# A change to a kernel

A Trainium2 kernel in raw Bass. Each change is traced through the code before it is run; then its result is given, and at the end why.

## The inputs

From the reference program:

~~~python
kernel_name = 'mk_recurrent_d2_jaxref_r8_7e1c09'
~~~

The reference program's inputs, by name, type and shape:

~~~text
L0_attn_x: float32 [8, 512, 128]
L0_attn_wq: float32 [128, 128]
L0_attn_wk: float32 [128, 128]
L0_attn_wv: float32 [128, 128]
L0_attn_wo: float32 [128, 128]
L0_ffn_positions: int32 [128]
L0_ffn_theta: float32 [32]
L0_ffn_gamma1: float32 [128]
L0_ffn_gamma2: float32 [128]
L0_ffn_q_w: float32 [128, 1024]
L0_ffn_q_b: float32 [1024]
L0_ffn_k_w: float32 [128, 1024]
L0_ffn_k_b: float32 [1024]
L0_ffn_v_w: float32 [128, 1024]
L0_ffn_v_b: float32 [1024]
L0_ffn_o_w: float32 [1024, 128]
L0_ffn_o_b: float32 [128]
L0_ffn_router_w: float32 [128, 31]
L0_ffn_router_b: float32 [31]
L0_ffn_sh_w1: float32 [128, 128]
L0_ffn_sh_b1: float32 [128]
L0_ffn_sh_w2: float32 [128, 128]
L0_ffn_sh_b2: float32 [128]
L0_ffn_re_w1: float32 [31, 128, 128]
L0_ffn_re_b1: float32 [31, 128]
L0_ffn_re_w2: float32 [31, 128, 128]
L0_ffn_re_b2: float32 [31, 128]
L1_attn_q_w: float32 [128, 128]
L1_attn_k_w: float32 [128, 128]
L1_attn_v_w: float32 [128, 128]
L1_attn_b_w: float32 [4, 128]
L1_attn_q_cw: float32 [128, 4]
L1_attn_k_cw: float32 [128, 4]
L1_attn_v_cw: float32 [128, 4]
L1_attn_fir_short_w: float32 [4, 32, 5]
L1_attn_fir_long_w: float32 [4, 32, 64]
L1_attn_mlp1_w: float32 [128, 144]
L1_attn_mlp1_b: float32 [128]
L1_attn_mlp2_w: float32 [4, 128]
L1_attn_mlp2_b: float32 [4]
L1_attn_logit_temp: float32 [1]
L1_attn_conv_res_logit: float32 [4]
L1_attn_norm_w: float32 [32]
L1_attn_o_w: float32 [128, 128]
L1_ffn_gate_W: float32 [8, 128]
L1_ffn_W_gate: float32 [8, 512, 128]
L1_ffn_W_up: float32 [8, 512, 128]
L1_ffn_W_down: float32 [8, 128, 512]
~~~

## The kernel

This version passes the check below. Parts that the changes do not touch are left out, as marked.

~~~python
from contextlib import ExitStack
import concourse.bass as bass
from concourse import mybir
import numpy as np
F32 = mybir.dt.float32
BF16 = mybir.dt.bfloat16
ALU = mybir.AluOpType
ACT = mybir.ActivationFunctionType
AX = mybir.AxisListType
P = 128
B, S = 8, 512
NB = S // P
NT = B * NB
# ... lines 14 to 23 left out
HL, CH, KC, KF, KL = 4, 32, 4, 5, 64
# ... lines 25 to 31 left out
        self.eng, self.sem, self.n = eng, sem, 0
    def restart(self):
        self.eng.sem_clear(self.sem)
        self.n = 0
# ... lines 36 to 49 left out
def after(eng, sem, count):
    if not isinstance(count, int) or count > 0:
        eng.wait_ge(sem, count)
def bc(ap, n, axis=1):
    u = ap.unsqueeze(axis)
    shape = list(u.shape)
    shape[axis] = n
    return u.to_broadcast(shape)
def prepare(nc, d, st):
    with ExitStack() as ctx:
        sb = lambda name, shape, dt=F32: ctx.enter_context(nc.sbuf_tensor("p_" + name, shape, dt))
        ps = [ctx.enter_context(nc.psum_tensor(f"prep_ps{i}", [P, 512], F32)) for i in range(7)]
        sem = Signals(nc, ctx, "p_")
# ... lines 63 to 65 left out
        sq = sb("sq", [P, NB, P])
# ... lines 67 to 96 left out
        consts_in, x_in = sem("consts_in"), [sem("x_in0"), sem("x_in1")]
# ... lines 98 to 102 left out
        mid_ready, low_ready, stores = sem("mid_ready"), sem("low_ready"), sem("stores")
# ... lines 104 to 200 left out
            def products(b):
                for i in range(2):
                    v.wait_ge(qk_done, 2 * b + i + 1)
                    v.wait_ge(rot_ready, 2 * b + i)
                    nc.vector.tensor_tensor(t1[i][:, :], ps[2 + 2 * i][:, :], c0[:, :], ALU.mult)
                    nc.vector.tensor_tensor(t2[i][:, :], ps[3 + 2 * i][:, :], s0[:, :], ALU.mult).then_inc(prod_ready, 1)
# ... lines 207 to 231 left out
            def roots(b):
                a.wait_ge(var_ready, b + 1)
                nc.scalar.activation(sd[:, :], var[:, :], ACT.Sqrt).then_inc(sd_ready, 1)
                a.wait_ge(xn_ready, b + 1)
                for t in range(NB):
                    last = nc.scalar.activation(sq[:, t, :], xn[:, t, :], ACT.Square, accum_out=ssq[:, t:t + 1])
                last.then_inc(ssq_ready, 1)
                a.wait_ge(ms_ready, b + 1)
                nc.scalar.activation(rms[:, :], ms[:, :], ACT.Sqrt).then_inc(rms_ready, 1)
# ... lines 241 to 271 left out
                    last = nc.tensor.transpose(ps[0][:, t * P:(t + 1) * P], xn[:, t, :], st["ident"][:, :])
# ... lines 273 to 288 left out
                    last = nc.tensor.transpose(ps[1][:, t * P:(t + 1) * P], xf[:, t, :], st["ident"][:, :])
# ... lines 290 to 309 left out
        sb = lambda name, shape, dt=F32: ctx.enter_context(nc.sbuf_tensor("a0_" + name, shape, dt))
        ps = lambda name, shape, dt=F32: ctx.enter_context(nc.psum_tensor("a0_" + name, shape, dt))
        sem = Signals(nc, ctx, "a0_")
# ... lines 313 to 437 left out
                    last = nc.tensor.transpose(Y[:, t * P:(t + 1) * P], oT[q % 2][:, t * P:(t + 1) * P], st["ident"][:, :])
# ... lines 439 to 540 left out
    sb = lambda name, shape, dt=F32: ctx.enter_context(nc.sbuf_tensor(name, shape, dt))
    return {
        "ident": sb("ident", [P, P]), "identb": sb("identb", [P, P], BF16),
# ... lines 544 to 553 left out
        sb = lambda name, shape, dt=F32: ctx.enter_context(nc.sbuf_tensor("a1_" + name, shape, dt))
        ps = lambda name, shape: ctx.enter_context(nc.psum_tensor("a1_" + name, shape, F32))
        sem = Signals(nc, ctx, "a1_")
# ... lines 557 to 565 left out
        qT, kT = two("qT", [P, S]), two("kT", [P, S])
# ... lines 567 to 601 left out
            def project(n, c):
                b, k = n // NPAIR, n % NPAIR
                if c == 0:
                    pe.wait_ge(w_in[k], 16)
                    pe.wait_ge(xT_in[b % 2], 16 * (b // 2) + 16)
                    if n == 1:
                        pe.wait_ge(v_ready, NB)
                    elif n == 2:
                        pe.wait_ge(qk_read, 4)
                    elif n > 2:
                        pe.wait_ge(v_ready, min(NB + n - 2, 2 * B * NB))
                        pe.wait_ge(qk_read, 2 * n)
                else:
                    pe.wait_ge(qk_read, 2 * n + 1)
                nc.tensor.matmul(X[:, :], w[:, k, c * P:(c + 1) * P], xT[b % 2][:, :], start=True, stop=True)\
                    .then_inc(qk_done, 1)
# ... lines 618 to 653 left out
                            last = nc.tensor.transpose(pt_ps[:, h, at], p[g % 4][:, h, at], st["ident"][:, :])
# ... lines 655 to 677 left out
                    last = nc.tensor.transpose(Y[:, t * P:(t + 1) * P], oT[:, t * P:(t + 1) * P], st["ident"][:, :])
# ... lines 679 to 805 left out
            def keep(g):
                n = g // 3
                a.wait_ge(pT_done, g + 1)
                after(a, ctx_done, n - 1)
                for i, c in BLOCKS[g % 3]:
                    last = nc.scalar.copy(e[n % 2][:, :, 0:i + 1, i * P:(i + 1) * P],
                                          pt_ps[:, :, c:c + width(i)].rearrange("p h (j q) -> p h j q", q=P))
                last.then_inc(e_ready, 1)
# ... lines 814 to 836 left out
def route(nc, d, st, x):
    G = 2 * NB
    rounds = NT // G
    with ExitStack() as ctx:
        sb = lambda name, shape, dt=F32: ctx.enter_context(nc.sbuf_tensor("r_" + name, shape, dt))
        sem = Signals(nc, ctx, "r_")
# ... lines 843 to 845 left out
        bank = lambda banks, t: banks[t // NB][:, t % NB * P:(t % NB + 1) * P]
        sq = sb("sq", [P, G, P])
# ... lines 848 to 860 left out
        consts_in, stores, dve = sem("consts_in"), sem("stores"), sem("dve_steps")
# ... lines 862 to 961 left out
                    last = nc.tensor.transpose(bank(anT_ps, t), an[:, t, :], st["ident"][:, :])
# ... lines 963 to 973 left out
                    last = nc.tensor.transpose(bank(gT_ps, t)[0:NE, :], gates[:, t, :], st["ident"][:, :])
                last.then_inc(gT_done, 1)
def experts(nc, d, st, x):
# ... lines 977 to 979 left out
    with ExitStack() as ctx:
        sb = lambda name, shape, dt=F32: ctx.enter_context(nc.sbuf_tensor("x_" + name, shape, dt))
        sem = Signals(nc, ctx, "x_")
# ... lines 983 to 994 left out
        consts_in, stores = x["consts_in"], sem("stores")
# ... lines 996 to 1020 left out
        def _(sp):
            def load(r):
                for q in range(2):
                    for dst, name in ((anT, "anT"), (g3T, "g3T"), (gT, "gT")):
                        sp.dma_start(dst[r % 2][q][:, :], d[name][r * 2 + q, :, :]).then_inc(seq_in[r % 2][q], 16)
            load(0)
            load(1)
            for r in range(B // 2):
                for q in range(2):
                    sp.wait_ge(y_ready, r * 2 + (q + 1))
                    sp.dma_start(d["yT"][r * 2 + q, :, :], y[q][:, :]).then_inc(stores, 16)
                if r + 2 < B // 2:
                    load(r + 2)
            sp.wait_ge(stores, 16 * B)
        @block.tensor
        def _(pe):
            pe.wait_ge(consts_in, 48)
# ... lines 1038 to 1072 left out
        def _(a):
            a.wait_ge(consts_in, 48)
# ... lines 1075 to 1086 left out
        def _(v):
            v.wait_ge(consts_in, 48)
# ... lines 1089 to 1101 left out
def join0(nc, d, st):
    with ExitStack() as ctx:
        sb = lambda name, shape, dt=F32: ctx.enter_context(nc.sbuf_tensor("j_" + name, shape, dt))
        sem = Signals(nc, ctx, "j_")
# ... lines 1106 to 1117 left out
        x_ready, var_ready, sd_ready, hs_ready, hT_ready = (sem(n) for n in
                                                            ("x_ready", "var_ready", "sd_ready", "hs_ready", "hT_ready"))
        dve, kept, hs_stored = sem("dve_steps"), sem("kept"), sem("hs_stored")
# ... lines 1121 to 1129 left out
        def _(gp):
            with gp.Fori(0, B) as b:
                gp.wait_ge(cT_done, b)
                nc.gpsimd.tensor_copy(cs[:, :, :], st["ctx0"][:, bass.ds(b * NB, NB), :]).then_inc(cs_ready, 1)
        @block.tensor
        def _(pe):
            pe.wait_ge(w_in, 16)
            with pe.Fori(0, B) as b:
# ... lines 1138 to 1140 left out
                    last = nc.tensor.transpose(y_ps[:, k * P:(k + 1) * P], yT[:, k * P:(k + 1) * P], st["ident"][:, :])
# ... lines 1142 to 1145 left out
                    last = nc.tensor.transpose(cT_ps[:, k * P:(k + 1) * P], cs[:, k, :], st["ident"][:, :])
# ... lines 1147 to 1154 left out
                pe.wait_ge(hT_ready, b)
                for k in range(NB):
                    last = nc.tensor.transpose(hT_ps[:, k * P:(k + 1) * P], hs[:, k, :], st["ident"][:, :])
                last.then_inc(hT_done, 1)
        @block.vector
        def _(v):
            step = Chain(v, dve)
            with v.Fori(0, B) as b:
                step.restart()
                at = st["acc"][:, bass.ds(b * NB, NB), :]
                tiles = lambda ap: ap.rearrange("p (t d) -> p t d", d=P)
                v.wait_ge(y_done, b + 1)
                v.wait_ge(g_ready, b)
                nc.vector.tensor_tensor(f[:, :, :], tiles(y_ps[:, :]), at, ALU.add).then_inc(f_ready, 1)
                v.wait_ge(g_ready, b + 1)
                v.wait_ge(s_done, b + 1)
                step(nc.vector.tensor_tensor(t[:, :, :], tiles(s_ps[:, :]), g[:, :, :], ALU.mult))
                v.wait_ge(tile_in, b * 32 + 32)
                v.wait_ge(kept, b)
# ... lines 1174 to 1191 left out
        def _(a):
            with a.Fori(0, B) as b:
                a.wait_ge(cT_done, b + 1)
                a.wait_ge(s_done, b)
                nc.scalar.copy(cT[:, :], cT_ps[:, :]).then_inc(cT_ready, 1)
                a.wait_ge(f_ready, b + 1)
                a.wait_ge(x_ready, b)
                nc.scalar.activation(g[:, :, :], f[:, :, :], ACT.Silu).then_inc(g_ready, 1)
                a.wait_ge(x_ready, b + 1)
                nc.scalar.copy(st["acc"][:, bass.ds(b * NB, NB), :], x1[:, :, :]).then_inc(kept, 1)
                a.wait_ge(var_ready, b + 1)
                nc.scalar.activation(sd[:, :], var[:, :], ACT.Sqrt).then_inc(sd_ready, 1)
                a.wait_ge(hs_ready, b + 1)
                nc.scalar.dma_start(d["hs"][b, :, :].rearrange("(t p) d -> p t d", p=P), hs[:, :, :]).then_inc(hs_stored, 16)
                a.wait_ge(hT_done, b + 1)
                nc.scalar.copy(st["hsT"][:, bass.ds(b * S, S)], hT_ps[:, :]).then_inc(hT_ready, 1)
            a.wait_ge(hs_stored, 16 * B)
def project1(nc, d, st):
    with ExitStack() as ctx:
# ... lines 1211 to 1396 stand in the diff
    with ExitStack() as ctx:
        sb = lambda name, shape, dt=F32: ctx.enter_context(nc.sbuf_tensor("l_" + name, shape, dt))
        sem = Signals(nc, ctx, "l_")
        ps = [ctx.enter_context(nc.psum_tensor(f"l_ps{i}", [P, 512], F32)) for i in range(2)]
        flip = sb("flip", [P, P])
        back = sb("back", [P, B * (NB + 1), P])
        cuts = B * (NB + 1) * P // 512
        piece = lambda ap, i: ap[:, i * 4:(i + 1) * 4, :].rearrange("p t c -> p (t c)")
        band = [sb(f"band{i}", [P, per, P + KL]) for i in range(2)]
        m, inv, prod = (sb(name, [P, NB, CH, CH]) for name in ("m", "inv", "prod"))
# ... lines 1407 to 1409 left out
        m_in, stored, dve, inv_ready = sem("m_in"), sem("stored"), sem("dve_steps"), sem("inv_ready")
        taps = bass.AP(d["fir_long"].tensor, 0, [[per * 3 * P, n], [1, P], [3 * P, per], [1, P + KL]])
        block = ctx.enter_context(nc.Block())
        @block.sync
        def _(sp):
            sp.dma_start(flip[:, :], d["flip"]).then_inc(flip_in, 16)
            sp.dma_start(m[:, :, :, :], d["m"].rearrange("b h t c i j -> (b h t) c i j")).then_inc(m_in, 16)
            for s in range(2):
                sp.dma_start(band[s][:, :, :], taps[s, :, :, :]).then_inc(band_in[s], 16)
            with sp.Fori(1, n // 2) as i:
                for s in range(2):
                    sp.wait_ge(done, i * 2 + (s - 1))
                    sp.dma_start(band[s][:, :, :], taps[i * 2 + s, :, :, :]).then_inc(band_in[s], 16)
# ... lines 1423 to 1426 left out
        def _(pe):
            pe.wait_ge(flip_in, 16)
            for i in range(cuts):
                if i >= 2:
                    pe.wait_ge(back_ready, i - 1)
                nc.tensor.matmul(ps[i % 2][:, :], flip[:, :], piece(st["vd"], i), start=True, stop=True).then_inc(back_done, 1)
            pe.wait_ge(back_ready, cuts)
            tiles = back[:, :, :].rearrange("p (b t) c -> p b t c", t=NB + 1)
            with pe.Fori(0, n // 2) as i:
                for s in range(2):
                    pe.wait_ge(band_in[s], i * 16 + 16)
                    pe.wait_ge(ready, i * 2)
                    for k in range(per):
                        c = i * (2 * per) + (s * per + k)
                        out = ps[s][:, k * NT:(k + 1) * NT]
                        nc.tensor.matmul(out, band[s][:, k, 0:P], tiles[:, :, 1:NB + 1, c], start=True, stop=False,
                                         skip_group_check=True)
                        last = nc.tensor.matmul(out[0:KL, :], band[s][:, k, P:P + KL], tiles[:, :, 0:NB, c],
# ... lines 1445 to 1447 left out
        def _(a):
            for i in range(cuts):
                a.wait_ge(back_done, i + 1)
                nc.scalar.copy(piece(back, i), ps[i % 2][:, :]).then_inc(back_ready, 1)
            with a.Fori(0, n // 2) as i:
                for s in range(2):
                    a.wait_ge(done, i * 2 + (s + 1))
                    nc.scalar.copy(st["long"][:, :, bass.ds(i * (2 * per) + s * per, per)],
                                   ps[s][:, 0:per * NT].rearrange("p (c t) -> p t c", t=NT)).then_inc(ready, 1)
# ... lines 1457 to 1470 left out
def scan(nc, d, st):
    with ExitStack() as ctx:
        sb = lambda name, shape, dt=F32: ctx.enter_context(nc.sbuf_tensor("c_" + name, shape, dt))
        sem = Signals(nc, ctx, "c_")
        ps = [ctx.enter_context(nc.psum_tensor(f"c_ps{i}", [P, 512], F32)) for i in range(8)]
        A, WS, DS, OUT = ps[0:2], ps[2:4], ps[4:6], ps[6:8]
        inv = sb("inv", [P, B * HL, P])
        kn, kb, vb = (sb(n, [P, B, P]) for n in ("kn", "kb", "vb"))
        qT, kT = sb("qT", [P, B, P]), sb("kT", [P, B, P])
# ... lines 1480 to 1482 left out
        mask = sb("mask", [P, P])
        hmask = sb("hmask", [P, P])
        zeros = sb("zeros", [1, 512], BF16)
        consts_in, zero = sem("consts_in"), sem("zero")
# ... lines 1487 to 1493 left out
        def _(sp):
            sp.dma_start(mask[:, :], d["mask_a"]).then_inc(consts_in, 16)
            sp.dma_start(hmask[:, :], d["mask_h"]).then_inc(consts_in, 16)
            sp.wait_ge(zero, 1)
            with sp.Fori(0, NB) as t:
                sp.wait_ge(w_done, t)
                for c in range(NB):
                    cc = slice(c * CH, (c + 1) * CH)
                    sp.dma_start(inv[cc, :, cc], d["t"][:, :, t, c, :, :].rearrange("b h m j -> m (b h) j"))\
                        .then_inc(uw_in, 16)
                for i, dst in ((2, vb), (1, kb)):
                    sp.dma_start(dst[:, :, :], d["tok"][i, :, t, :, :].rearrange("b p c -> p b c")).then_inc(uw_in, 16)
# ... lines 1506 to 1509 left out
                sp.dma_start(kn[:, :, :], d["tok"][0, :, t, :, :].rearrange("b p c -> p b c")).then_inc(qk_in, 16)
        @block.gpsimd
        def _(gp):
            nc.gpsimd.memset(zeros[:, :], 0.0)
            nc.gpsimd.memset(state_[:, :, :], 0.0)
            nc.gpsimd.memset(inv[:, :, :], 0.0).then_inc(zero, 1)
        @block.tensor
        def _(pe):
            pe.wait_ge(zero, 1)
            def clear(banks):
                for bank in banks:
                    nc.tensor.matmul(bank[:, :], zeros[0:1, 0:P], zeros[0:1, :], start=True, stop=False,
                                     skip_group_check=True)
            clear(DS)
            with pe.Fori(0, NB) as t:
                pe.wait_ge(uw_in, t * (6 * 16) + 6 * 16)
                pe.wait_ge(at_ready, t * HL * 2)
                for b in range(B):
                    for h in range(HL):
                        hh = slice(h * CH, (h + 1) * CH)
# ... lines 1530 to 1534 left out
                for b in range(B):
                    for h in range(HL):
                        hh = slice(h * CH, (h + 1) * CH)
# ... lines 1538 to 1543 left out
                for k in range(HL * 2):
                    h, s = k // 2, k % 2
                    hh = slice(h * CH, (h + 1) * CH)
# ... lines 1547 to 1554 left out
                for c in range(NB):
                    cc = slice(c * CH, (c + 1) * CH)
# ... lines 1557 to 1565 left out
                    for b in range(B):
                        last = nc.tensor.matmul(DS[b // half][:, (b % half) * P:(b % half + 1) * P],
                                                kn[cc, b, :], ua[cc, b, :], start=False, stop=False,
                                                skip_group_check=True)
                    last.then_inc(ds_done, 1)
                pe.wait_ge(at_ready, t * (HL * 2) + HL * 2)
                for b in range(B):
                    for h in range(HL):
                        hh = slice(h * CH, (h + 1) * CH)
# ... lines 1575 to 1579 left out
        def _(v):
            v.wait_ge(consts_in, 32)
            v.wait_ge(zero, 1)
            seqs = lambda bank: bank[:, :].rearrange("p (b c) -> p b c", c=P)
            with v.Fori(0, NB) as t:
# ... lines 1585 to 1590 left out
                for c in range(NB):
                    cc = slice(c * CH, (c + 1) * CH)
# ... lines 1593 to 1604 left out
        def _(a):
            seqs = lambda bank: bank[:, :].rearrange("p (b c) -> p b c", c=P)
            with a.Fori(0, NB) as t:
# ... lines 1608 to 1618 left out
                for s in range(2):
                    tiles = st["delta"][:, :, :].rearrange("p (b t) c -> p b t c", t=NB)
                    last = nc.scalar.copy(tiles[:, s * half:(s + 1) * half, t, :], seqs(OUT[s]))
                last.then_inc(out_ready, 1)
def gate1(nc, d, st):
    G = NB * HL
    with ExitStack() as ctx:
        sb = lambda name, shape, dt=F32: ctx.enter_context(nc.sbuf_tensor("g_" + name, shape, dt))
        sem = Signals(nc, ctx, "g_")
        ps = [ctx.enter_context(nc.psum_tensor(f"g_ps{i}", [P, 512], F32)) for i in range(8)]
# ... lines 1629 to 1637 left out
        dev, sq, dsq = (sb(n, [P, 4, S]) for n in ("dev", "sq", "dsq"))
# ... lines 1639 to 1647 left out
        consts_in, zero, dve, act = sem("consts_in"), sem("zero"), sem("dve_steps"), sem("act_steps")
        temp0_ready, temp1_ready, temp2_ready = sem("temp0"), sem("temp1"), sem("temp2")
        x_ready, dev_ready, sq_ready, l2_ready = sem("x_ready"), sem("dev_ready"), sem("sq_ready"), sem("l2_ready")
        sum_ready, stat_ready, statT_done, statT_ready = (sem(n) for n in ("sum_ready", "stat_ready", "statT_done", "statT_ready"))
        h_done, h_ready, z_part, z_ready, ez_ready = (sem(n) for n in ("h_done", "h_ready", "z_part", "z_ready", "ez_ready"))
        o_ready, osq_ready, ms_ready, rt_ready, on_ready = (sem(n) for n in ("o_ready", "osq_ready", "ms_ready", "rt_ready", "on_ready"))
# ... lines 1654 to 1675 left out
                nc.gpsimd.tensor_copy(hT[:, :], st["hsT"][:, bass.ds(b * S, S)]).then_inc(x_ready, 1)
# ... lines 1677 to 1682 left out
        def _(v):
# ... lines 1684 to 1692 left out
            def sequence(b, x):
# ... lines 1694 to 1733 left out
                for i in range(4):
                    dst = o if i == 0 else mix
# ... lines 1736 to 1828 left out
                    last = nc.tensor.transpose(ps[5][:, t * P:(t + 1) * P], on[:, t * P:(t + 1) * P], st["ident"][:, :])
# ... lines 1830 to 1839 left out
def sinkhorn(nc, d, st):
    FOLD = 5
    with ExitStack() as ctx:
        sb = lambda name, shape, dt=F32: ctx.enter_context(nc.sbuf_tensor("k_" + name, shape, dt))
        sem = Signals(nc, ctx, "k_")
        lg_ps, t_ps, m_ps, s_ps = (ctx.enter_context(nc.psum_tensor("k_" + n, [P, 512], F32))
# ... lines 1846 to 1851 left out
        both = sb("both", [P, NT, NE2], BF16)
# ... lines 1853 to 1855 left out
        tiles, owner, passed = sb("tiles", [1, TILES1]), sb("owner", [1, TILES1]), sb("passed", [1, TILES1, NE2])
# ... lines 1857 to 1863 left out
        consts_in, lg_done, zero, dve = sem("consts_in"), sem("lg_done"), sem("zero"), sem("dve_steps")
# ... lines 1865 to 1874 left out
            sp.dma_start(tiles[:, :], d["tiles"]).then_inc(consts_in, 16)
# ... lines 1876 to 1885 left out
                last = nc.tensor.matmul(lg_ps[:, t * NE2:(t + 1) * NE2], st["hsT"][:, t * P:(t + 1) * P], w[:, :],
                                        start=True, stop=True)
# ... lines 1888 to 1891 left out
                nc.tensor.transpose(t_ps[0:NE2, 0:P], cm[:, :], st["ident"][:, :]).then_inc(cmT_done, 1)
                pe.wait_ge(topb_ready, i + 1)
                nc.tensor.matmul(m_ps[:, 0:NE2], topb[:, :], st["ident"][0:NE2, 0:NE2], start=True, stop=True)\
# ... lines 1895 to 1906 left out
        def _(v):
# ... lines 1908 to 1977 left out
            for i, s in enumerate((1, 2, 4)):
                src, dst = ends[i % 2], ends[1 - i % 2]
# ... lines 1980 to 2007 left out
def experts1(nc, d, st):
# ... lines 2009 to 2011 left out
    with ExitStack() as ctx:
        sb = lambda name, shape, dt=F32: ctx.enter_context(nc.sbuf_tensor("f_" + name, shape, dt))
        sem = Signals(nc, ctx, "f_")
        bank = lambda n: ctx.enter_context(nc.psum_tensor("f_" + n, [P, 512], F32))
# ... lines 2016 to 2023 left out
        both = [sb(f"both{i}", [P, TOPK2, NB, P]) for i in range(2)]
# ... lines 2025 to 2031 left out
        scaled, sum_ready, silu_ready, mul_ready, out_ready = (sem(n) for n in
# ... lines 2033 to 2091 left out
                    last = nc.tensor.transpose(x_ps[j % 2][:, i * P:(i + 1) * P], xr[j % 3][:, i, 0:P], st["ident"][:, :])
# ... lines 2093 to 2122 left out
        def _(a):
            def copy_x(j):
                a.wait_ge(xT_done, j + 1)
                after(a, gu_done, (j - 1) * F)
                nc.scalar.copy(xT[j % 2][:, :], x_ps[j % 2][:, 0:TILE1]).then_inc(xT_ready, 1)
            copy_x(0)
            copy_x(1)
            for j in range(TILES1):
                for f in range(F):
# ... lines 2132 to 2134 left out
                    nc.scalar.activation(g[f % 2][:, :], gu_ps[f % 2][:, 0:TILE1], ACT.Silu).then_inc(g_ready, 1)
                if j + 2 < TILES1:
                    copy_x(j + 2)
            for b in range(B):
                a.wait_ge(sum_ready, b + 1)
                after(a, mul_ready, b - 1)
                nc.scalar.activation(sg[b % 2][:, :, :], both[b % 2][:, 0, :, :], ACT.Silu).then_inc(silu_ready, 1)
        @block.vector
        def _(v):
            def keep(j):
                v.wait_ge(down_done, j + 1)
                if j >= 2:
                    v.wait_ge(y_out[j % 2], 16 * H * (j // 2))
                nc.vector.tensor_copy(yr[j % 2][:, :, :], y_ps[j % 2][:, 0:TILE1].rearrange("p (i c) -> p i c", c=P))\
                    .then_inc(yr_ready, 1)
# ... lines 2150 to 2166 left out
            def finish(b):
                at = slice(b * NB, (b + 1) * NB)
                v.wait_ge(silu_ready, b + 1)
# ... lines 2170 to 2178 left out
def program(nc, d):
    with ExitStack() as ctx:
        sb = lambda name, shape, dt=F32, c=ctx: c.enter_context(nc.sbuf_tensor(name, shape, dt))
        st = state(nc, ctx)
        st["acc"] = sb("acc", [P, NT, P])
        st["hsT"] = sb("hsT", [P, B * S])
        with ExitStack() as c1:
# ... lines 2186 to 2191 left out
            with ExitStack() as c2:
                xsem = Signals(nc, c2, "xc_")
                x = {"w": [sb(f"x_w{c}", [P, X_PER, 2 * P + 1], F32, c2) for c in range(X_GROUPS)],
                     "self": sb("x_self", [3 * NE, NE, P], F32, c2), "b2": sb("x_b2", [NE, P], F32, c2),
                     "sh_b2": sb("x_sh_b2", [P, 1], F32, c2), "consts_in": xsem("consts_in"),
# ... lines 2197 to 2202 left out
            st["vd"] = sb("vd", [P, B * (NB + 1), P], F32, c1)
            st["short"] = sb("short", [P, NT, P], F32, c1)
# ... lines 2205 to 2213 left out
        st["rows"] = sb("rows", [P, TOPK2, NT, P + 1])
        sinkhorn(nc, d, st)
        experts1(nc, d, st)
def layout(inputs):
# ... lines 2218 to 2220 left out
    wq, wk, wv, wo = (f("L0_attn_" + n) for n in ("wq", "wk", "wv", "wo"))
    a["w0"] = np.concatenate([wq.T, wq[swap].T, wk.T, wk[swap].T, wv.T, wo.T], axis=1)
# ... lines 2223 to 2226 left out
    a["cos0"] = np.cos(angles).astype(np.float32).T[lane]
    a["sin0"] = np.sin(angles).astype(np.float32).T[lane] * sign[:, None]
    a["sign"] = sign[:, None]
    a["ident"] = np.eye(P, dtype=np.float32)
    a["flip"] = np.ascontiguousarray(a["ident"][::-1])
    q, k = np.indices((P, P))
    a["mask_q"] = np.where(k > q, np.float32(NEG), np.float32(0))
    a["mask_k"] = np.ascontiguousarray(a["mask_q"].T)
# ... lines 2235 to 2243 left out
    qb, kb = f("L0_ffn_q_b"), f("L0_ffn_k_b")
    cols = [np.arange(P) + P * p for p in range(NPAIR)]
    a["w1"] = np.stack([np.concatenate([qw[:, c], kw[:, c], qb[c][:, None], qb[c][swap][:, None],
                                        kb[c][:, None], kb[c][swap][:, None]], axis=1) for c in cols])
    a["w1v"] = vw
    a["wo1"] = np.concatenate([ow.reshape(NPAIR, P, P), f("L0_ffn_v_b").reshape(NPAIR, P, 1)], axis=2)
    a["gamma2"] = f("L0_ffn_gamma2")[None]
    a["router_w"] = f("L0_ffn_router_w")
    a["router_b"] = f("L0_ffn_router_b")[None]
    a["down"] = np.arange(NE, 0, -1, dtype=np.float32)[None]
    w1s = np.concatenate([f("L0_ffn_sh_w1")[None], f("L0_ffn_re_w1")])
    w2s = np.concatenate([f("L0_ffn_sh_w2")[None], f("L0_ffn_re_w2")])
    b1s = np.concatenate([f("L0_ffn_sh_b1")[None], f("L0_ffn_re_b1")])
    a["w2"] = np.concatenate([w1s, w2s, b1s[:, :, None]], axis=2)
    a["b2"] = f("L0_ffn_re_b2")
    a["sh_b2"] = f("L0_ffn_sh_b2")[:, None]
    a["sel_e"] = np.tile(np.repeat(np.eye(NE, dtype=np.float32), P, axis=1).reshape(NE, NE, P), (3, 1, 1))
# ... lines 2261 to 2266 stand in the diff
    a["fir_long"] = taps
    same = (q // CH) == (k // CH)
    a["mask_m"] = np.where(same & (k < q), np.float32(-1), np.float32(0))
    a["mask_a"] = np.where(same & (k >= q), np.float32(1), np.float32(0))
    a["mask_h"] = same.astype(np.float32)
    mlp1 = l("mlp1_w")
    blocks = [mlp1[:, :P].T]
    for head in range(HL):
        block = np.zeros((P, P), np.float32)
        block[head * CH:head * CH + 16] = mlp1[:, P:].T
# ... lines 2277 to 2279 left out
    a["mlp2"] = l("mlp2_w").T
    a["mlp2_b"] = l("mlp2_b")[None]
    a["wo3"] = l("o_w").T
# ... lines 2283 to 2286 left out
    a["gate_w"] = m("gate_W").T
    a["down2"] = np.arange(NE2, 0, -1, dtype=np.float32)[None]
    wd = m("W_down").transpose(0, 2, 1).reshape(NE2, DF // P, P, P).transpose(0, 2, 1, 3).reshape(NE2, P, DF)
    a["wgud"] = np.stack([m("W_gate").transpose(0, 2, 1), m("W_up").transpose(0, 2, 1), wd], axis=2)
    a["below"] = np.where(q < k, np.float32(1), np.float32(0))
    a["tiles"] = np.arange(TILES1, dtype=np.float32)[None]
    token = np.arange(NT, dtype=np.int32)[None] * P + np.arange(P, dtype=np.int32)[:, None]
# ... lines 2294 to 2298 left out
def scratch(nc, d):
# ... lines 2300 to 2306 left out
    d["tok"] = dr("tok_d", (3, B, NB, P, P))
    d["chan"] = dr("chan_d", (2, B, P, S))
    d["m"] = dr("m_d", (B, HL, NB, NB, CH, CH))
# ... lines 2310 to 2312 left out
    d["t"] = dr("t_d", (B, HL, NB, NB, CH, CH))
# ... lines 2314 to 2324 left out
~~~

## The check

Each version is built for the chip and then run in the instruction-level simulator with its race detector on. The run must end, and the outputs must be finite and agree with the reference within bounds. A version can fail by a data race, a semaphore race, a deadlock, NaN or inf, wrong values, a read of memory that it has not written, or a refusal by the build. The simulator fills memory that was never written with NaN and refuses most reads of bytes that still belong to an earlier tile. The race detector takes semaphore waits and drains, with what follows from them, as order. Queue order serves between TensorE's matmuls and transposes, except in the row-tile case below; on another engine it does not order a compute instruction's write after an earlier compute instruction's read, whatever the distance. It also counts as data races, when nothing orders them, two engines on one PSUM bank and 32-partition quadrant, reads included; two matmuls from different row tiles of one tiling mode into one bank and quadrant; and two Pool instructions in which different Q7 cores both read or both write the same 16 partitions, the cores being counted from each operand's start partition. A wait on an engine's compute instruction covers its earlier compute instructions. Most reads of SBUF or PSUM bytes last written under another tensor's name are refused, padding included.

## Change 1, to the kernel above

~~~diff
--- before.py
+++ after.py
@@ -1211,186 +1211,251 @@
         sb = lambda name, shape, dt=F32: ctx.enter_context(nc.sbuf_tensor("q_" + name, shape, dt))
         sem = Signals(nc, ctx, "q_")
         ps = [ctx.enter_context(nc.psum_tensor(f"q_ps{i}", [P, 512], F32)) for i in range(8)]
+        k_ps, v_ps, q_ps = ps[0:3]
+        tok_ps = {"q": ps[3], "k": ps[4], "v": ps[5]}
+        turn_ps = [ps[6], ps[7], ps[5]]
+        m_ps = [ps[0], ps[1], ps[2], ps[6]]
+        beta_ps, short_ps = ps[7], ps[7]
         w = sb("w", [P, 3 * P + HL])
+        wq = sb("wq", [P, KC, P])
+        taps = sb("taps", [P, KC, P])
         cw = sb("cw", [P, 3, KC])
         fw = sb("fw", [P, KF])
-        lead = 16
-        pre = [sb(f"pre{i}", [P, lead + S]) for i in range(3)]
-        conv = [sb(f"conv{i}", [P, S]) for i in range(3)]
-        hT = sb("hT", [P, S])
-        qT, kT = sb("qT", [P, S]), sb("kT", [P, S])
-        vT = sb("vT", [P, lead + S])
+        conv = {name: sb("conv_" + name, [P, S]) for name in ("k", "v")}
+        chan = {name: sb("chan_" + name, [P, S]) for name in ("q", "k", "v")}
         shT = sb("shT", [P, S])
         sq = sb("sq", [P, 2, S])
-        beta = sb("beta", [P, NB, HL])
+        beta = sb("beta", [P, B, NB * HL])
         ss, rt, rn = (sb(n, [P, 2, NB * HL]) for n in ("ss", "rt", "rn"))
-        qn, kn, kb, vb = (sb(n, [P, NB, P]) for n in ("qn", "kn", "kb", "vb"))
-        nT = [sb(f"nT{i}", [P, S]) for i in range(3)]
-        m = sb("m", [P, HL, NB, P])
+        qn = sb("qn", [P, NB, P])
+        kn, kb, vb = ([sb(f"{n}{i}", [P, NB, P]) for i in range(2)] for n in ("kn", "kb", "vb"))
+        nT = [[sb(f"nT{i}{j}", [P, S]) for j in range(3)] for i in range(2)]
+        m = [sb(f"m{i}", [P, HL, NB, P]) for i in range(2)]
         mask = sb("mask", [P, P])
-        consts_in, stores, dve = sem("consts_in"), sem("stores"), sem("dve_steps")
-        hT_ready, proj_done, pre_ready, conv_ready, silu_ready = (sem(n) for n in
-            ("hT_ready", "proj_done", "pre_ready", "conv_ready", "silu_ready"))
-        short_ready, tok_done, sq_ready, ss_ready, rt_ready = (sem(n) for n in
-            ("short_ready", "tok_done", "sq_ready", "ss_ready", "rt_ready"))
-        beta_done, norm_ready, nT_done, nT_ready = (sem(n) for n in
-            ("beta_done", "norm_ready", "nT_done", "nT_ready"))
-        m_done, m_ready, sh_done, vd_ready = sem("m_done"), sem("m_ready"), sem("sh_done"), sem("vd_ready")
-        sg_ready, zero = sem("sg_ready"), sem("zero")
+        consts_in, dve, zero = sem("consts_in"), sem("dve_steps"), sem("zero")
+        beta_done, beta_ready, wq_ready = sem("beta_done"), sem("beta_ready"), sem("wq_ready")
+        proj_done = {name: sem("proj_done_" + name) for name in ("k", "v", "q")}
+        conv_ready = {name: sem("conv_ready_" + name) for name in ("k", "v")}
+        silu_ready = {name: sem("silu_ready_" + name) for name in ("k", "v", "q")}
+        short_ready, pair_done, tok_done, sq_ready, ss_ready, rt_ready = (sem(n) for n in
+            ("short_ready", "pair_done", "tok_done", "sq_ready", "ss_ready", "rt_ready"))
+        norm_ready, nT_done, nT_ready = (sem(n) for n in ("norm_ready", "nT_done", "nT_ready"))
+        m_done, m_ready, sh_done, kept = sem("m_done"), sem("m_ready"), sem("sh_done"), sem("kept")
+        tok_stored, chan_stored, m_stored = ([sem(f"{n}{i}") for i in range(2)] for n in
+                                             ("tok_stored", "chan_stored", "m_stored"))
         block = ctx.enter_context(nc.Block())
-        n_stores = 5 + NB * HL
+        seq = lambda b: slice(b * S, (b + 1) * S)
+        tile = lambda t: slice(t * P, (t + 1) * P)
+        n_m = NB * HL
         @block.sync
         def _(sp):
-            for dst, src in ((w[:, :], d["w3"]), (cw[:, :, :], d["cw"]), (fw[:, :], d["fir_short"]),
-                             (mask[:, :], d["mask_m"])):
+            for dst, src in ((w[:, :], d["w3"]), (taps[:, :, :], d["cwq"].partition_broadcast(P)), (cw[:, :, :], d["cw"]),
+                             (fw[:, :], d["fir_short"]), (mask[:, :], d["mask_m"])):
                 sp.dma_start(dst, src).then_inc(consts_in, 16)
-            with sp.Fori(0, B) as b:
+            for b in range(B):
+                z = b % 2
                 sp.wait_ge(norm_ready, b + 1)
-                for i, src in enumerate((kn, kb, vb)):
-                    sp.dma_start(d["tok"][i, b, :, :, :].rearrange("t p c -> p t c"), src[:, :, :]).then_inc(stores, 16)
+                for i, src in enumerate((kn[z], kb[z], vb[z])):
+                    sp.dma_start(d["tok"][i, b, :, :, :].rearrange("t p c -> p t c"), src[:, :, :]).then_inc(tok_stored[z], 16)
                 sp.wait_ge(nT_ready, b + 1)
                 for i in range(2):
-                    sp.dma_start(d["chan"][i, b, :, :], nT[i][:, :]).then_inc(stores, 16)
+                    sp.dma_start(d["chan"][i, b, :, :], nT[z][i][:, :]).then_inc(chan_stored[z], 16)
                 sp.wait_ge(m_ready, b + 1)
                 for h in range(HL):
                     for c in range(NB):
                         cc = slice(c * CH, (c + 1) * CH)
-                        sp.dma_start(d["m"][b, h, :, c, :, :].rearrange("t i j -> i t j"), m[cc, h, :, cc])\
-                            .then_inc(stores, 16)
-            sp.wait_ge(stores, 16 * n_stores * B)
+                        sp.dma_start(d["m"][b, h, :, c, :, :].rearrange("t i j -> i t j"), m[z][cc, h, :, cc])\
+                            .then_inc(m_stored[z], 16)
+            for z in range(2):
+                sp.wait_ge(tok_stored[z], 48 * (B // 2))
+                sp.wait_ge(chan_stored[z], 32 * (B // 2))
+                sp.wait_ge(m_stored[z], 16 * n_m * (B // 2))
         @block.gpsimd
         def _(gp):
-            for t in pre + [vT]:
-                nc.gpsimd.memset(t[:, 0:lead], 0.0)
             for b in range(B):
                 last = nc.gpsimd.memset(st["vd"][:, b * (NB + 1), :], 0.0)
             last.then_inc(zero, 1)
-            with gp.Fori(0, B) as b:
-                gp.wait_ge(beta_done, b)
-                nc.gpsimd.tensor_copy(hT[:, :], st["hsT"][:, bass.ds(b * S, S)]).then_inc(hT_ready, 1)
         @block.tensor
         def _(pe):
-            pe.wait_ge(consts_in, 64)
-            with pe.Fori(0, B) as b:
-                pe.wait_ge(hT_ready, b + 1)
-                pe.wait_ge(m_ready, b)
-                for i in range(3):
-                    nc.tensor.matmul(ps[i][:, :], w[:, i * P:(i + 1) * P], hT[:, :], start=True, stop=True)\
-                        .then_inc(proj_done, 1)
+            pe.wait_ge(consts_in, 80)
+            def project(b):
+                after(pe, m_ready, b - 1)
+                for bank, name, i in ((k_ps, "k", 1), (v_ps, "v", 2)):
+                    nc.tensor.matmul(bank[:, :], w[:, i * P:(i + 1) * P], st["hsT"][:, seq(b)], start=True, stop=True)\
+                        .then_inc(proj_done[name], 1)
+                if b == 0:
+                    pe.wait_ge(wq_ready, 1)
+                for sh in range(KC):
+                    last = nc.tensor.matmul(q_ps[:, sh:S], wq[:, KC - 1 - sh, :], st["hsT"][:, b * S:(b + 1) * S - sh],
+                                            start=sh == 0, stop=sh == KC - 1, skip_group_check=True)
+                last.then_inc(proj_done["q"], 1)
+            def turn_normed(b):
+                pe.wait_ge(norm_ready, b + 1)
+                pe.wait_ge(kept, b + 1)
+                for i, src in enumerate((qn, kn[b % 2], kb[b % 2])):
+                    for t in range(NB):
+                        last = nc.tensor.transpose(turn_ps[i][:, tile(t)], src[:, t, :], st["ident"][:, :])
+                last.then_inc(nT_done, 1)
+            def turn_raw(b):
+                for name in ("k", "q", "v"):
+                    pe.wait_ge(silu_ready[name], b + 1)
+                    if name == "v":
+                        after(pe, nT_ready, b)
+                    for t in range(NB):
+                        last = nc.tensor.transpose(tok_ps[name][:, tile(t)], chan[name][:, tile(t)], st["ident"][:, :])
+                    if name == "q":
+                        last.then_inc(pair_done, 1)
+                last.then_inc(tok_done, 1)
+            def products(b):
+                pe.wait_ge(nT_ready, b + 1)
                 for t in range(NB):
-                    last = nc.tensor.matmul(ps[3][:, t * HL:(t + 1) * HL], hT[:, t * P:(t + 1) * P],
-                                            w[:, 3 * P:3 * P + HL], start=True, stop=True)
-                last.then_inc(beta_done, 1)
-                pe.wait_ge(nT_ready, b)
-                for i, src in enumerate((qT[:, :], kT[:, :], vT[:, lead:lead + S])):
-                    pe.wait_ge(silu_ready, b * 3 + (i + 1))
-                    for t in range(NB):
-                        last = nc.tensor.transpose(ps[4 + i][:, t * P:(t + 1) * P], src[:, t * P:(t + 1) * P],
-                                                   st["ident"][:, :])
-                last.then_inc(tok_done, 1)
+                    for h in range(HL):
+                        hh = slice(h * CH, (h + 1) * CH)
+                        last = nc.tensor.matmul(m_ps[h][:, tile(t)], nT[b % 2][2][hh, tile(t)], nT[b % 2][1][hh, tile(t)],
+                                                start=True, stop=True)
+                        if t == NB - 1:
+                            last.then_inc(m_done, 1)
+            def turn_short(b):
                 pe.wait_ge(short_ready, b + 1)
-                pe.wait_ge(vd_ready, b)
                 for t in range(NB):
-                    last = nc.tensor.transpose(ps[7][:, t * P:(t + 1) * P], shT[:, t * P:(t + 1) * P], st["ident"][:, :])
+                    last = nc.tensor.transpose(short_ps[:, tile(t)], shT[:, tile(t)], st["ident"][:, :])
                 last.then_inc(sh_done, 1)
-                pe.wait_ge(norm_ready, b + 1)
-                pe.wait_ge(vd_ready, b + 1)
-                for i, src in enumerate((qn, kn, kb)):
-                    for t in range(NB):
-                        last = nc.tensor.transpose(ps[4 + i][:, t * P:(t + 1) * P], src[:, t, :], st["ident"][:, :])
-                last.then_inc(nT_done, 1)
-                pe.wait_ge(nT_ready, b + 1)
-                pe.wait_ge(sg_ready, b + 1)
-                for h in range(HL):
-                    hh = slice(h * CH, (h + 1) * CH)
-                    for t in range(NB):
-                        tt = slice(t * P, (t + 1) * P)
-                        last = nc.tensor.matmul(ps[h][:, tt], nT[2][hh, tt], nT[1][hh, tt], start=True, stop=True)
-                last.then_inc(m_done, 1)
+            for n in range(NT):
+                last = nc.tensor.matmul(beta_ps[:, n * HL:(n + 1) * HL], st["hsT"][:, tile(n)],
+                                        w[:, 3 * P:3 * P + HL], start=True, stop=True)
+            last.then_inc(beta_done, 1)
+            for b in range(B + 1):
+                if b < B:
+                    project(b)
+                if b:
+                    turn_normed(b - 1)
+                if b < B:
+                    turn_raw(b)
+                if b:
+                    products(b - 1)
+                if b < B:
+                    if b == 0:
+                        pe.wait_ge(beta_ready, 1)
+                    turn_short(b)
         @block.vector
         def _(v):
             step = Chain(v, dve)
-            v.wait_ge(consts_in, 64)
-            v.wait_ge(zero, 1)
-            with v.Fori(0, B) as b:
-                step.restart()
-                for i in range(3):
-                    v.wait_ge(pre_ready, b * 3 + (i + 1))
-                    v.wait_ge(silu_ready, b * 3)
-                    x = lambda j: pre[i][:, lead - KC + 1 + j:lead - KC + 1 + j + S]
-                    step(nc.vector.tensor_scalar(conv[i][:, :], x(0), cw[:, i, 0:1], None, ALU.mult))
-                    for j in range(1, KC):
-                        op = nc.vector.scalar_tensor_tensor(out=conv[i][:, :], in0=x(j), scalar=cw[:, i, j:j + 1],
-                                                            in1=conv[i][:, :], op0=ALU.mult, op1=ALU.add)
-                        if j < KC - 1:
-                            step(op)
-                        else:
-                            op.then_inc(conv_ready, 1)
-                v.wait_ge(silu_ready, b * 3 + 3)
-                v.wait_ge(sh_done, b)
-                x = lambda j: vT[:, lead - KF + 1 + j:lead - KF + 1 + j + S]
-                step(nc.vector.tensor_scalar(shT[:, :], x(0), fw[:, 0:1], None, ALU.mult))
-                for j in range(1, KF):
-                    op = nc.vector.scalar_tensor_tensor(out=shT[:, :], in0=x(j), scalar=fw[:, j:j + 1],
-                                                        in1=shT[:, :], op0=ALU.mult, op1=ALU.add)
-                    if j < KF - 1:
+            v.wait_ge(consts_in, 80)
+            for j in range(KC):
+                last = nc.vector.tensor_tensor(wq[:, j, :], w[:, 0:P], taps[:, j, :], ALU.mult)
+            last.then_inc(wq_ready, 1)
+            heads = lambda ap: ap.rearrange("p (g e) -> p g e", e=CH)
+            flat = lambda ap: ap.rearrange("p t (h e) -> p (t h) e", e=CH)
+            def convolve(b, name, bank, i):
+                v.wait_ge(proj_done[name], b + 1)
+                v.wait_ge(silu_ready[name], b)
+                step(nc.vector.tensor_scalar(conv[name][:, :], bank[:, :], cw[:, i, KC - 1:KC], None, ALU.mult))
+                for sh in range(1, KC):
+                    op = nc.vector.scalar_tensor_tensor(out=conv[name][:, sh:], in0=bank[:, 0:S - sh],
+                                                        scalar=cw[:, i, KC - 1 - sh:KC - sh], in1=conv[name][:, sh:],
+                                                        op0=ALU.mult, op1=ALU.add)
+                    if sh < KC - 1:
+                        step(op)
+                    else:
+                        op.then_inc(conv_ready[name], 1)
+            def shorten(b):
+                v.wait_ge(silu_ready["v"], b + 1)
+                after(v, sh_done, b)
+                step(nc.vector.tensor_scalar(shT[:, :], chan["v"][:, :], fw[:, KF - 1:KF], None, ALU.mult))
+                for sh in range(1, KF):
+                    op = nc.vector.scalar_tensor_tensor(out=shT[:, sh:], in0=chan["v"][:, 0:S - sh],
+                                                        scalar=fw[:, KF - 1 - sh:KF - sh], in1=shT[:, sh:],
+                                                        op0=ALU.mult, op1=ALU.add)
+                    if sh < KF - 1:
                         step(op)
                     else:
                         op.then_inc(short_ready, 1)
+            def squares(b):
                 v.wait_ge(sq_ready, b + 1)
                 step(nc.vector.tensor_reduce(ss[:, :, :], sq[:, :, :].rearrange("p i (g e) -> p i g e", e=CH),
                                              AX.X, ALU.add))
                 nc.vector.tensor_scalar(ss[:, :, :], ss[:, :, :], 1e-6, None, ALU.add).then_inc(ss_ready, 1)
+            def masked(b):
+                if b >= 2:
+                    v.wait_ge(m_stored[b % 2], 16 * n_m * (b // 2))
+                for h in range(HL):
+                    v.wait_ge(m_done, b * HL + h + 1)
+                    last = nc.vector.tensor_tensor(m[b % 2][:, h, :, :], m_ps[h][:, :].rearrange("p (t j) -> p t j", j=P),
+                                                   bc(mask[:, :], NB), ALU.mult)
+                last.then_inc(m_ready, 1)
+            def normalise(b):
                 v.wait_ge(rt_ready, b + 1)
                 step(nc.vector.reciprocal(rn[:, :, :], rt[:, :, :]))
-                v.wait_ge(sg_ready, b + 1)
-                step(nc.vector.tensor_scalar(beta[:, :, :], beta[:, :, :], 1e-6, None, ALU.max))
-                v.wait_ge(nT_done, b)
-                v.wait_ge(stores, b * (16 * n_stores))
-                heads = lambda ap: ap.rearrange("p (g e) -> p g e", e=CH)
-                flat = lambda ap: ap.rearrange("p t (h e) -> p (t h) e", e=CH)
-                betas = bc(beta[:, :, :].rearrange("p t h -> p (t h)"), CH, 2)
-                nc.vector.tensor_tensor(flat(qn[:, :, :]), heads(ps[4][:, :]), bc(rn[:, 0, :], CH, 2), ALU.mult)
-                nc.vector.tensor_tensor(flat(vb[:, :, :]), heads(ps[6][:, :]), betas, ALU.mult)
-                step(nc.vector.tensor_tensor(flat(kn[:, :, :]), heads(ps[5][:, :]), bc(rn[:, 1, :], CH, 2), ALU.mult))
-                nc.vector.tensor_tensor(flat(kb[:, :, :]), flat(kn[:, :, :]), betas, ALU.mult).then_inc(norm_ready, 1)
-                v.wait_ge(m_done, b + 1)
-                for h in range(HL):
-                    last = nc.vector.tensor_tensor(m[:, h, :, :], ps[h][:, :].rearrange("p (t j) -> p t j", j=P),
-                                                   bc(mask[:, :], NB), ALU.mult)
-                last.then_inc(m_ready, 1)
+                v.wait_ge(tok_done, b + 1)
+                after(v, nT_done, b)
+                if b >= 2:
+                    v.wait_ge(tok_stored[b % 2], 48 * (b // 2))
+                z = b % 2
+                betas = bc(beta[:, b, :], CH, 2)
+                nc.vector.tensor_tensor(flat(qn[:, :, :]), heads(tok_ps["q"][:, :]), bc(rn[:, 0, :], CH, 2), ALU.mult)
+                step(nc.vector.tensor_tensor(flat(kn[z][:, :, :]), heads(tok_ps["k"][:, :]), bc(rn[:, 1, :], CH, 2), ALU.mult))
+                nc.vector.tensor_tensor(flat(vb[z][:, :, :]), heads(tok_ps["v"][:, :]), betas, ALU.mult)
+                nc.vector.tensor_tensor(flat(kb[z][:, :, :]), flat(kn[z][:, :, :]), betas, ALU.mult).then_inc(norm_ready, 1)
+            for b in range(B + 1):
+                step.restart()
+                if b < B:
+                    convolve(b, "k", k_ps, 1)
+                    convolve(b, "v", v_ps, 2)
+                    shorten(b)
+                    if b == 0:
+                        v.wait_ge(beta_ready, 1)
+                        step(nc.vector.tensor_scalar(beta[:, :, :], beta[:, :, :], 1e-6, None, ALU.max))
+                    squares(b)
+                if b:
+                    masked(b - 1)
+                if b < B:
+                    normalise(b)
         @block.scalar
         def _(a):
-            with a.Fori(0, B) as b:
+            tiles = lambda ap: ap.rearrange("p (t c) -> p t c", c=P)
+            a.wait_ge(beta_done, 1)
+            nc.scalar.activation(beta[:, :, :], beta_ps[:, 0:NT * HL].rearrange("p (b g) -> p b g", b=B), ACT.Sigmoid)\
+                .then_inc(beta_ready, 1)
+            a.wait_ge(zero, 1)
+            def activate(b, name, src):
+                a.wait_ge(conv_ready[name] if name != "q" else proj_done["q"], b + 1)
+                after(a, tok_done, b)
+                if name == "v":
+                    after(a, short_ready, b)
+                nc.scalar.activation(chan[name][:, :], src[:, :], ACT.Silu).then_inc(silu_ready[name], 1)
+            def copy_turned(b):
+                z = b % 2
+                a.wait_ge(nT_done, b + 1)
+                if b >= 2:
+                    a.wait_ge(m_done, (b - 1) * HL)
+                    a.wait_ge(chan_stored[z], 32 * (b // 2))
                 for i in range(3):
-                    a.wait_ge(proj_done, b * 3 + (i + 1))
-                    a.wait_ge(conv_ready, b * 3)
-                    nc.scalar.copy(pre[i][:, lead:], ps[i][:, :]).then_inc(pre_ready, 1)
-                a.wait_ge(beta_done, b + 1)
-                nc.scalar.activation(beta[:, :, :], ps[3][:, 0:NB * HL].rearrange("p (t h) -> p t h", h=HL), ACT.Sigmoid)\
-                    .then_inc(sg_ready, 1)
-                for i, dst in enumerate((qT[:, :], kT[:, :], vT[:, lead:lead + S])):
-                    a.wait_ge(conv_ready, b * 3 + (i + 1))
-                    a.wait_ge(tok_done, b)
-                    a.wait_ge(short_ready, b)
-                    nc.scalar.activation(dst, conv[i][:, :], ACT.Silu).then_inc(silu_ready, 1)
-                a.wait_ge(tok_done, b + 1)
-                for i in range(2):
-                    last = nc.scalar.activation(sq[:, i, :], ps[4 + i][:, :], ACT.Square)
+                    last = nc.scalar.copy(nT[z][i][:, :], turn_ps[i][:, :])
+                last.then_inc(nT_ready, 1)
+            def roots(b):
+                a.wait_ge(pair_done, b + 1)
+                after(a, ss_ready, b)
+                after(a, norm_ready, b)
+                for i, name in enumerate(("q", "k")):
+                    last = nc.scalar.activation(sq[:, i, :], tok_ps[name][:, :], ACT.Square)
                 last.then_inc(sq_ready, 1)
                 a.wait_ge(ss_ready, b + 1)
                 nc.scalar.activation(rt[:, :, :], ss[:, :, :], ACT.Sqrt).then_inc(rt_ready, 1)
-                a.wait_ge(norm_ready, b + 1)
-                tiles = lambda ap: ap.rearrange("p (t c) -> p t c", c=P)
-                nc.scalar.copy(st["vd"][:, bass.ds(b * 5 + 1, NB), :], tiles(ps[6][:, :]))
+            def keep(b):
+                a.wait_ge(tok_done, b + 1)
+                nc.scalar.copy(st["vd"][:, b * (NB + 1) + 1:(b + 1) * (NB + 1), :], tiles(tok_ps["v"][:, :]))
                 a.wait_ge(sh_done, b + 1)
-                nc.scalar.copy(st["short"][:, bass.ds(b * NB, NB), :], tiles(ps[7][:, :])).then_inc(vd_ready, 1)
-                a.wait_ge(nT_done, b + 1)
-                a.wait_ge(m_done, b)
-                a.wait_ge(stores, b * (16 * n_stores))
-                for i in range(3):
-                    last = nc.scalar.copy(nT[i][:, :], ps[4 + i][:, :])
-                last.then_inc(nT_ready, 1)
+                nc.scalar.copy(st["short"][:, b * NB:(b + 1) * NB, :], tiles(short_ps[:, :])).then_inc(kept, 1)
+            for b in range(B + 1):
+                if b < B:
+                    activate(b, "k", conv["k"])
+                    activate(b, "q", q_ps)
+                    activate(b, "v", conv["v"])
+                if b:
+                    copy_turned(b - 1)
+                if b < B:
+                    roots(b)
+                    keep(b)
 def filter_and_solve(nc, d, st):
     per = 8
     n = P // per
@@ -2261,6 +2326,7 @@
     l = lambda name: f("L1_attn_" + name)
     a["w3"] = np.concatenate([l("q_w").T, l("k_w").T, l("v_w").T, l("b_w").T], axis=1)
     a["cw"] = np.stack([l("q_cw"), l("k_cw"), l("v_cw")], axis=1)
+    a["cwq"] = l("q_cw").T.reshape(1, KC, P)
     a["fir_short"] = l("fir_short_w").reshape(P, KF)
     taps = np.zeros((P, 3 * P), np.float32)
     taps[:, P - 1:P - 1 + KL] = l("fir_long_w").reshape(P, KL)[:, ::-1]
~~~

### Trace

1. The hunks, in order.
- Banks: `k_ps`=0, `v_ps`=1, `q_ps`=2; `tok_ps` q=3, k=4, v=5; `turn_ps`=6,7,5; `m_ps`=0,1,2,6; `beta_ps`=`short_ps`=7.
- SBUF: `wq`, `taps`, `chan` are new; `pre`, `hT`, `vT` and the `lead` padding go; `beta` becomes [P,8,16]; `kn`, `kb`, `vb`, `nT`, `m` are doubled.
- Semaphores: per-name `proj_done`, `conv_ready`, `silu_ready`; new `pair_done`, `kept`, `wq_ready`, `beta_ready`; per-slot `tok_stored`, `chan_stored`, `m_stored`.
- SyncE: five constant loads, Python loop, slot `z = b % 2`.
- GpSimd: only the `vd` memsets remain.
- TensorE, VectorE, ScalarE: unrolled over `range(B + 1)`, stages of b and b-1 interleaved.
- `layout`: adds `cwq`, shape (1,4,128).

2. Program orders.
- TensorE: beta matmuls; project(0), turn_raw(0), turn_short(0); project(1), turn_normed(0), turn_raw(1), products(0), turn_short(1); at b=8 turn_normed(7), products(7).
- VectorE: `wq`; convolve k, v, shorten, squares, normalise for 0; then the same for 1 with masked(0) before normalise(1).
- ScalarE: Sigmoid; activate k, q, v, roots(0), keep(0); activate(1), copy_turned(0), roots(1), keep(1).

3. Counts. Five loads give 5×16 = 80, matching both `wait_ge(consts_in, 80)`, and only the full total is awaited. Per slot, four sequences give `tok_stored` 3×16×4 = 192 = 48×4, `chan_stored` 128, `m_stored` 16×16×4 = 1024. normalise(2) waits for `tok_stored[0]` ≥ 48, and the stores of sequence 2 need `norm_ready` 3, so only sequence 0 can fill it. `chan_stored` and `m_stored` are fenced likewise by `nT_ready` and `m_ready`. The declaration of `d["cwq"]` and the body of `Chain` are left out.

4. Operands. `beta_ps[:, n*4:(n+1)*4]` ends at column 128 for n=31, inside bank 7. Each VectorE instruction in `convolve`, `normalise` and `masked` has at most one PSUM tensor input. GpSimd touches SBUF only. `st["hsT"]` is written in `join0` under its own name. `wq` is written before `wq_ready`, which project(0) awaits. `conv[name]` and `shT` are written whole by the first `tensor_scalar` before the shifted adds read them. SBUF grows by about 14 KiB per partition; the total cannot be formed from the printed lines.

5. Values. Old tap j multiplied the input shifted by KC-1-j; the new code uses tap `KC - 1 - sh` at shift sh, over columns sh to 511. For q, sh=0 has `start=True` and covers all 512 columns, so the bits are set and sh=1..3 accumulate. `wq[:, j, :]` scales output channel c by `q_cw[c, j]`, which is what `cwq` holds. `beta` column n×4+h with n = b×4+t matches `(t h)` within b. The arithmetic agrees with the old form.

6. Banks 0 to 2. Can project(1) overwrite what is still read? It has no `m_ready` wait (`after(pe, m_ready, 0)`), but turn_raw(0) waited for `silu_ready` k, q, v ≥ 1. The k and v increments follow `conv_ready`, hence the VectorE reads of banks 0 and 1; the q increment is the read of bank 2 itself. products(0) follows turn_raw(1), with the same waits at 2. project(2) waits for `m_ready` ≥ 1, the end of masked(0). All three are fenced.

7. products: heads 0..3 are row tiles at partitions 0, 32, 64, 96, and go to banks 0, 1, 2, 6, one bank each, so no two row tiles share a bank. `m_done` rises at t=3 per head; masked(0) reads bank 0 at `m_done` 1, when the remaining matmuls target banks 1, 2, 6.

8. Bank 6. products(0) waits for `nT_ready` 1, after copy_turned(0) read it. turn_normed(1) follows project(2) and its `m_ready` ≥ 1. At b=8 there is no project, but turn_normed(7) waits for `norm_ready` 8, and normalise(7) follows masked(6) on VectorE, so that wait covers it.

9. Bank 7. Sigmoid read, then `pe.wait_ge(beta_ready, 1)` before turn_short(0). keep(0) reads it, and turn_normed(0) waits for `kept` 1. turn_short(1) follows products(0), which waited for `nT_ready` 1. Every reader is ScalarE and every write is fenced.

10. Banks 3 and 4. The Squares in roots(0) wait for `pair_done` 1; the VectorE reads in normalise(0) follow `rt_ready` 1, from a later ScalarE instruction, so the two readers are ordered. turn_raw(1) follows turn_normed(0) with `norm_ready` 1. roots(1) also has `after(a, norm_ready, b)`, which protects `rt` too.

11. Bank 5. Writes first: the v transposes of turn_raw(1) have `after(pe, nT_ready, b)`, and turn_normed(0) waits for `norm_ready` 1 and `kept` 1, which cover both readers of the tokens. Are those two readers ordered against each other?
- ScalarE, keep(0): `a.wait_ge(tok_done, b + 1)`, then `nc.scalar.copy(st["vd"][...], tiles(tok_ps["v"][:, :]))`.
- VectorE, normalise(0): waits `rt_ready` 1 and `tok_done` 1, then `tensor_tensor(flat(vb[z]...), heads(tok_ps["v"][:, :]), betas, ALU.mult)`.
The copy comes after the Sqrt that raises `rt_ready`, so the VectorE wait does not cover it, and VectorE never waits on `kept`. In the other direction, ScalarE has waited on `norm_ready` only through `after(a, norm_ready, 0)`, which emits nothing; `ss_ready` 1 precedes normalise(0), and the `sh_done` wait stands after the copy. The old block had `a.wait_ge(norm_ready, b + 1)` directly before this copy, and the diff removes it. Both instructions read all 128 partitions of bank 5. The Trainium skill, page "PSUM — Partial Sum Buffer", states that two different engines on one bank and quadrant collide, ScalarE read against VectorE read included, and the check counts this. For b=4, ScalarE holds `norm_ready` ≥ 4 where 5 is needed, and for b=7 it holds 7 against 8. The pair is unordered on every trip.

12. Remaining reuse. `chan` writes wait for `tok_done` b, and for `short_ready` b on v. `conv` writes wait for `silu_ready` b, `shT` for `sh_done` b, `sq` for `ss_ready` b, `qn` for `nT_done` b. `rn` is rewritten after `rt_ready` b+1, which follows `norm_ready` b. `nT[0]` at b=2 waits for `m_done` 4, the end of products(0). The max on `beta` is a `step` ahead of its readers.

13. Deadlock? keep(1) needs `sh_done` 2; turn_short(1) needs products(0), hence `nT_ready` 1, and copy_turned(0) stands earlier on ScalarE. copy_turned(0) needs turn_normed(0), whose `norm_ready` 1 and `kept` 1 come from trip 0. squares(1) needs the Squares in roots(1), which wait only for `pair_done` 2 and trip-0 counts. masked(0) needs products(0), which needs nothing later on VectorE. The chain advances through b=8.

14. Weighing. Counts, values, write fences and progress close on printed lines. The one open fault is step 11: the ScalarE copy in keep(0) and the VectorE `vb` multiply in normalise(0) read bank 5 with no wait between them in either direction, on any schedule, already at b=0. The forecast is a data race reported as a PSUM bank conflict.

Verdict before the run: it fails with a data race (chance of passing: 5 in 100).

### Result

The version failed with a data race.

~~~text
PsumBankConflict: PSUM bank conflict (core 0): DVE READ(q_ps5) and the earlier Activation READ(q_ps5) both use PSUM bank 5, partitions 0-31, and nothing orders them: the earlier instruction is Activation instruction #1606 and engine DVE is only synchronized with Activation instructions through #1605.
Prior Instruction I-22418 : ACT TensorCopy wait:S[q_tok_done]>=1 out=[dt.float32@vd_set+128:[[5120, 128], [1, 512]]] in=[dt.float32@q_ps5_set:[[512, 128], [1, 512]]] 
Current Instruction I-22014 : DVE TensorTensor wait:S[q_dve_steps]>=14 out=[dt.float32@q_vb0_set:[[512, 128], [1, 512]]] in=[dt.float32@q_ps5_set:[[512, 128], [1, 512]], dt.float32@q_beta_set:[[128, 128], [1, 16], [0, 32]]] op=AluOpType.mult 
~~~

## Trying a fix

Step 11 found this fault. Activation #1606 is the `vd` copy of `keep(0)` after `q_tok_done` 1; the DVE TensorTensor is the `vb` multiply behind `q_dve_steps` 14, synchronized only through #1605. The copy must wait again for that trip's `norm_ready`, whose increment follows `vb`.

~~~diff
--- before.py
+++ after.py
@@ -1444,4 +1444,5 @@
             def keep(b):
                 a.wait_ge(tok_done, b + 1)
+                a.wait_ge(norm_ready, b + 1)
                 nc.scalar.copy(st["vd"][:, b * (NB + 1) + 1:(b + 1) * (NB + 1), :], tiles(tok_ps["v"][:, :]))
                 a.wait_ge(sh_done, b + 1)
~~~

Every `vd` copy now follows the same trip's `vb` multiply. The new risk is a cycle: `normalise(b)` stands behind `masked(b - 1)`, which needs `products(b - 1)` and thus `nT_ready` b, raised by `copy_turned(b - 1)` ahead of `keep(b)` on ScalarE. `roots(b)` is ahead as well, and no part of that chain needs `kept` b+1. The remaining doubt is a second fault or a space total hidden behind this report. Chance of passing: 88 in 100.

The patched version passed the check.

The run confirms that waiting for the trip's own `norm_ready` removes the report and that the block runs to its end; the patched version was not run on a chip. The patch cures the fault. It gives up the chance for the `vd` copy to overlap `normalise(b)`, up to the `kb` multiply, and keeps the rest of the change. A `kept` wait on VectorE before the `vb` multiply is another place, untested.

## Why change 1 failed

The rule that decides is in the message and in the Trainium skill, "PSUM — Partial Sum Buffer": two engines may not access one bank and 32-partition quadrant at once, reads against reads included. In the passing kernel both reads also stood, protected by `a.wait_ge(norm_ready, b + 1)` directly before the copy.

A chip would be harmed if the reads overlap: that page reports error 1004 and mostly wrong data for colliding readers (not run on a chip).

The trace in hindsight. Step 11 decided it and holds. Steps 3, 4 and 12 rested on left-out lines: the declaration of `d["cwq"]`, the body of `Chain`, the SBUF total, and the place in `program` where `project1` is called after `join0`, whose write of `st["hsT"]` is printed. Step 14 went too far in saying that counts, values, write fences and progress close on printed lines, since they also use these. The failing version built and ran to the conflict, which settles the declaration and the space. The patched version differs only in one added wait, which supports the counts, values and progress in the simulator only. The trace named no second fault, and the run showed none.

To carry over. When a change moves or drops the waits around a PSUM bank that both ScalarE and VectorE read in one 32-partition quadrant, check that one reader waits, directly or through a chain of waits, on a semaphore raised by the other's read or by a later compute instruction or drain of that engine; a shared wait on the TensorE writer does not order them.
